# A change to a kernel

A Trainium2 kernel in raw Bass. Each change is traced through the code before it is run; then its result is given, and at the end why.

## The inputs

From the reference program:

~~~python
kernel_name = 'mk_xattn_seq_d4_seqx_r8_248a11'
~~~

The reference program's inputs, by name, type and shape:

~~~text
x: float32 [8, 128, 128]
ctx_2048: float32 [8, 128, 256]
mask_S_fk1: float32 [128]
mask_S_fk0: float32 [128]
L0_xattn_wq: float32 [128, 128]
L0_xattn_wk: float32 [256, 32]
L0_xattn_wv: float32 [256, 32]
L0_xattn_wo: float32 [128, 128]
L0_xattn_norm_w: float32 [128]
L1_xattn_Wq: float32 [128, 1024]
L1_xattn_Wk: float32 [256, 1024]
L1_xattn_Wv: float32 [256, 1024]
L1_xattn_Wo: float32 [1024, 128]
L1_xattn_bo: float32 [128]
L1_xattn_token_indices_A: int32 [2]
L1_xattn_token_indices_B: int32 [2]
L2_xattn_Wq: float32 [128, 1024]
L2_xattn_Wk: float32 [256, 1024]
L2_xattn_Wv: float32 [256, 1024]
L2_xattn_Wo: float32 [1024, 128]
L2_xattn_bo: float32 [128]
L2_xattn_token_indices_A: int32 [2]
L2_xattn_token_indices_B: int32 [2]
L3_xattn_wq: float32 [128, 128]
L3_xattn_wk: float32 [256, 32]
L3_xattn_wv: float32 [256, 32]
L3_xattn_wo: float32 [128, 128]
L3_xattn_norm_w: float32 [128]
~~~

## The kernel

This version passes the check below.

~~~python
from contextlib import ExitStack
import numpy as np
import concourse.bass as bass
from concourse import mybir
ALU = mybir.AluOpType
ACT = mybir.ActivationFunctionType
F32 = mybir.dt.float32
F32R = mybir.dt.float32r
I32 = mybir.dt.int32
P = 128
B, T, C = 8, 128, 128
S, CT = 128, 256
HEADS = 16
WIDE_D, NARROW_D = 64, 8
KV_HEADS = 4
REP = HEADS // KV_HEADS
INNER = HEADS * WIDE_D
SUPPRESS = 20.0
NARROW_SCALE = float(1.0 / np.sqrt(np.float32(NARROW_D)))
EPS = 1e-5
CC = CT // P
IC = INNER // P
BANK = 512
PAIRS = B // 2
PAIR = 2 * S
NARROW = (0, 3)
LAYER_MASKS = 2 * 2
HUGE = 3.0e38
KV_C = KV_HEADS * NARROW_D
PART = KV_HEADS * NARROW_D
STACK = 3 * PART
NQ, NO = 0, 2 * REP * STACK
NARROW_COLS = NO + 2 * C
NK, NV = 0, 2 * CC * STACK
NARROW_KV = NV + 2 * CC * KV_C
PIECE = CC * BANK
WQ, WO = 0, INNER
QO_COLS = INNER + IC * C
ROWS = [(2 * turn + p, l) for turn in range(2) for l in range(4) for p in range(2)]
JOBS = [(l, 2 * p + b) for p, l in ROWS for b in range(2)]
NJOBS = len(JOBS)
NARROW_JOBS = [n for n, (l, b) in enumerate(JOBS) if l in NARROW]
WIDE_ROWS = [(p, l) for p, l in ROWS if l not in NARROW]
NARROW_ROWS = [(p, l) for p, l in ROWS if l in NARROW]
KV_RING = 3
KD_RING = 2
PROBS_RING = 3
PROBST_RING = 3
FILLS = {
    -1: ["kn0.0"],
    0: ["vn0"], 1: ["k0.0", "kn1.0"], 2: ["k0.1", "k0.2"], 3: ["k0.3", "v0.0"], 4: ["vn1", "v0.1"],
    5: ["v0.2", "bias"], 6: ["v0.3", "k1.0"], 7: ["k1.1", "k1.2"],
    8: ["k1.3"], 9: ["v1.0"], 10: ["v1.1", "kn0.3"], 11: ["v1.2", "vn2"], 12: ["v1.3", "k2.0"], 13: ["k2.1"],
    14: ["k2.2"], 15: ["k2.3", "v2.0"], 16: ["v2.1", "k3.0"], 17: ["k3.1"], 18: ["v2.2", "k3.2"], 19: ["v2.3"],
    20: ["k3.3"], 21: ["v3.0"], 22: ["v3.1"], 23: ["v3.2", "kn1.3"],
    24: ["v3.3"], 25: ["k4.0", "kn2.0"], 26: ["k4.1", "vn3"], 27: ["k4.2"], 28: ["k4.3"], 29: ["v4.0", "kn3.0"],
    30: ["v4.1", "v4.2"], 31: ["v4.3"], 32: ["k5.0", "k5.1"], 33: ["k5.2"], 34: ["k5.3", "v5.0"], 35: ["v5.1"],
    36: ["v5.2", "v5.3"], 37: ["k6.0"], 38: ["k6.1", "k6.2"], 39: ["k6.3", "v6.0"],
    41: ["v6.1"], 43: ["kn2.3", "v6.2"], 44: ["v6.3"], 45: ["k7.0"], 46: ["k7.1"], 47: ["k7.2"], 48: ["k7.3"],
    50: ["v7.0"], 52: ["v7.1"], 53: ["kn3.3"], 54: ["v7.2"], 55: ["v7.3"],
}
FILL_ORDER = [name for t in sorted(FILLS) for name in FILLS[t]]
LAST_FILL = max(FILLS)
KN_ORDER = [name for name in FILL_ORDER if name.startswith("kn")]
def fill_bank(name):
    return FILL_ORDER.index(name) % 2
def fill_count(name):
    return FILL_ORDER.index(name) // 2 + 1
def job(n):
    return JOBS[n] if 0 <= n < NJOBS else (None, None)
def is_narrow(n):
    return 0 <= n < NJOBS and JOBS[n][0] in NARROW
def is_wide(n):
    return 0 <= n < NJOBS and JOBS[n][0] not in NARROW
def uses(n, h):
    return sum(2 if is_wide(m) else 1 for m in range(n)) + (h + 1 if is_wide(n) else 1)
def scores_bank(o):
    return "fill" if o >= LAST_FILL + 2 and o % 2 == 1 else "scores"
def previous_scores(o):
    return next((m for m in range(o - 1, -1, -1) if scores_bank(m) == scores_bank(o)), None)
def query_half(n):
    return 2 * n - 3 if n >= 2 and is_narrow(n - 1) else 2 * n - 2
def narrow_index(n):
    return NARROW_JOBS.index(n)
def build(nc, xT, ctxT, narrow_w, narrow_kv, kv_w, qo_w, small, tokens, outT):
    with ExitStack() as ctx:
        def sb(name, shape, dt=F32):
            return ctx.enter_context(nc.sbuf_tensor(name, shape, dt))
        def sem(name):
            return ctx.enter_context(nc.semaphore(name))
        def pair(name):
            return [sem(f"{name}_{i}") for i in range(2)]
        def bank(name):
            return ctx.enter_context(nc.psum_tensor(name, [P, BANK], F32))
        scores_ps = [bank(f"scores_ps{i}") for i in range(2)]
        pt_ps = [bank(f"pt_ps{i}") for i in range(2)]
        fill_ps = [bank(f"fill_ps{i}") for i in range(2)]
        v_ps, q_ps = bank("v_ps"), bank("q_ps")
        banks = {"scores": scores_ps, "fill": fill_ps}
        y_ps, ms_ps = v_ps[:, 0:T], v_ps[:, T:T + 2]
        wn = sb("wn", [P, NARROW_COLS])
        wn_hi = sb("wn_hi", [P, NARROW_KV], F32R)
        wn_lo = sb("wn_lo", [P, NARROW_KV], F32R)
        w_qo = sb("w_qo", [P, 2, QO_COLS])
        w_hi = sb("w_hi", [P, 8, PIECE], F32R)
        w_lo = sb("w_lo", [P, 8, PIECE], F32R)
        smalls = sb("smalls", [P, P + REP + 4 + 2 + 1])
        identity = smalls[:, 0:P]
        rep_mask = smalls[:, P:P + REP]
        vec = smalls[:, P + REP:P + REP + 4]
        mask = smalls[:, P + REP + 4:P + REP + 6]
        key_index = smalls[:, P + REP + 6:]
        tok_i = sb("tok_i", [P, LAYER_MASKS, 2], I32)
        tok_f = sb("tok_f", [P, LAYER_MASKS, 4])
        suppress = sb("suppress", [P, 2])
        col_bias = sb("col_bias", [P, 2, S])
        no_bias = sb("no_bias", [P, 1])
        mean_w = sb("mean_w", [P, P])
        half_power = sb("half_power", [P, 1])
        x = sb("x", [P, B, T])
        x_sq = sb("x_sq", [P, 2, T])
        rms = sb("rms", [P, 2])
        inv_rms = sb("inv_rms", [P, 2])
        c_hi = sb("c_hi", [P, PAIRS, CC, PAIR], F32R)
        c_lo = sb("c_lo", [P, PAIRS, CC, PAIR], F32R)
        kT = sb("kT", [P, KV_RING, IC, PAIR])
        v = sb("v", [P, KV_RING, 2, INNER])
        kn_raw = sb("kn_raw", [P, 2, PAIR])
        kn = sb("kn", [P, 2, PAIR], F32R)
        kd = sb("kd", [P, KD_RING, KV_HEADS, S], F32R)
        vn = sb("vn", [P, B, 2, KV_C])
        v_narrow = sb("v_narrow", [P, 2, KV_HEADS * (PART + NARROW_D)])
        qT = sb("qT", [P, IC, T])
        qn = sb("qn", [P, 2, REP, T], F32R)
        oT = sb("oT", [P, IC, T])
        probs = sb("probs", [P, PROBS_RING, 2, BANK])
        probsT = sb("probsT", [P, PROBST_RING, 2, BANK])
        negmax = sb("negmax", [P, 2, 2, 4])
        rowsum = sb("rowsum", [P, 2, 2, 4])
        inv = sb("inv", [P, 2, 2, 4])
        keys_space = [kT[:, i].rearrange("p c t -> p (c t)") for i in range(KV_RING)]
        values_space = [v[:, i].rearrange("p b i -> p (b i)") for i in range(KV_RING)]
        PIECE_SPACE = [keys_space[1], keys_space[1], keys_space[2], keys_space[2],
                       values_space[1], values_space[1], keys_space[2], keys_space[2]]
        piece_in = [PIECE_SPACE[i][:, i % 2 * PIECE:(i % 2 + 1) * PIECE] for i in range(8)]
        CONTEXT_SPACE = [values_space[0], values_space[0], values_space[2], values_space[2]]
        c_in = [CONTEXT_SPACE[p][:, p % 2 * CC * PAIR:(p % 2 + 1) * CC * PAIR].rearrange("p (c t) -> p c t", c=CC)
                for p in range(PAIRS)]
        wn_in = oT[:].rearrange("p c t -> p (c t)")[:, 0:NARROW_KV]
        scratch = qT[:].rearrange("p c t -> p (c t)")
        diagonals = scratch[:, 0:2 * 2 * S].rearrange("p (j s) -> p j s", j=4)
        hits = sb("hits", [P, 2, 2])
        only_a = sb("only_a", [P, 2])
        tokens_loaded, smalls_loaded, qo_loaded = sem("tokens_loaded"), sem("smalls_loaded"), pair("qo_loaded")
        narrow_q_loaded, narrow_o_loaded, narrow_kv_loaded = (
            pair("narrow_q_loaded"), sem("narrow_o_loaded"), sem("narrow_kv_loaded"))
        x_loaded = [sem(f"x_loaded_{p}") for p in range(2)]
        c_loaded = [sem(f"c_loaded_{p}") for p in range(PAIRS)]
        piece_loaded = [sem(f"piece_loaded_{i}") for i in range(8)]
        narrow_hi, narrow_lo, norms_folded = sem("narrow_hi"), sem("narrow_lo"), sem("norms_folded")
        piece_hi = sem("piece_hi")
        piece_lo = [sem("piece_lo_0"), sem("piece_lo_1"), sem("piece_lo_2")]
        c_rounded, c_split = sem("c_rounded"), sem("c_split")
        rest_rounded, rest_split = sem("rest_rounded"), sem("rest_split")
        ones_made, zeros_made, setup_step, diagonals_made, bias_made = (
            sem("ones_made"), sem("zeros_made"), sem("setup_step"), sem("diagonals_made"), sem("bias_made"))
        sq_ready, rms_out, rms_made = sem("sq_ready"), sem("rms_out"), sem("rms_made")
        fill_full, fill_read = pair("fill_full"), pair("fill_read")
        kn_rounded, kn_split, kd_made, vn_made = sem("kn_rounded"), sem("kn_split"), sem("kd_made"), sem("vn_made")
        q_full, q_read, ms_full = sem("q_full"), sem("q_read"), sem("ms_full")
        qn_hi_made, qn_lo_made = sem("qn_hi_made"), sem("qn_lo_made")
        scores_full, scores_read = pair("scores_full"), pair("scores_read")
        exps_made, inv_made, probs_made = pair("exps_made"), pair("inv_made"), pair("probs_made")
        pt_full, pt_read = pair("pt_full"), pair("pt_read")
        v_full, v_read = sem("v_full"), sem("v_read")
        y_full, y_read = sem("y_full"), sem("y_read")
        out_stored = sem("out_stored")
        HALVES = [(n, h) for n in range(NJOBS + 2) for h in range(2)]
        def valid(o):
            return 0 <= o < 2 * NJOBS
        def scalar_copy(o):
            return valid(o) and is_narrow(o // 2)
        block = ctx.enter_context(nc.Block())
        @block.sync
        def _(sp):
            def piece(i):
                sp.dma_start(piece_in[i], kv_w[:, i]).then_inc(piece_loaded[i], 16)
            def context(p):
                sp.dma_start(c_in[p], ctxT[:, :, p * PAIR:(p + 1) * PAIR]).then_inc(c_loaded[p], 16)
            def narrow_q(n):
                cols = slice(NQ + n * REP * STACK, NQ + (n + 1) * REP * STACK)
                sp.dma_start(wn[:, cols], narrow_w[:, cols]).then_inc(narrow_q_loaded[n], 16)
            context(0)
            narrow_q(0)
            sp.dma_start(x[:, 0:2], xT[:, 0:2 * T].rearrange("c (b t) -> c b t", b=2)).then_inc(x_loaded[0], 16)
            piece(0)
            piece(1)
            context(1)
            sp.dma_start(wn[:, NO:], narrow_w[:, NO:]).then_inc(narrow_o_loaded, 16)
            narrow_q(1)
            piece(2)
            piece(3)
            sp.dma_start(x[:, 2:], xT[:, 2 * T:].rearrange("c (b t) -> c b t", b=B - 2)).then_inc(x_loaded[1], 16)
            sp.dma_start(w_qo[:, 0], qo_w[:, 0]).then_inc(qo_loaded[0], 16)
            piece(4)
            piece(5)
            context(2)
            context(3)
            for i in range(6, 8):
                sp.wait_ge(piece_lo[0], 4)
                piece(i)
            sp.dma_start(w_qo[:, 1], qo_w[:, 1]).then_inc(qo_loaded[1], 16)
            for n in range(NJOBS):
                l, b = job(n)
                if l == 3:
                    sp.wait_ge(y_read, n + 1)
                    sp.dma_start(outT[:, b * T:(b + 1) * T], x[:, b, :]).then_inc(out_stored, 16)
            sp.wait_ge(out_stored, 16 * B)
        @block.gpsimd
        def _(pool):
            def split_context(p):
                if p > 1:
                    pool.wait_ge(c_loaded[p], 16)
                    nc.gpsimd.tensor_copy(c_hi[:, p], c_in[p]).then_inc(rest_rounded, 1)
                pool.wait_ge(rest_rounded, p)
                nc.gpsimd.tensor_tensor(c_lo[:, p], c_in[p], c_hi[:, p].bitcast(F32),
                                        ALU.subtract).then_inc(rest_split, 1)
            def split_keys(name):
                i = KN_ORDER.index(name)
                pool.wait_ge(fill_read[fill_bank(name)], fill_count(name))
                nc.gpsimd.tensor_copy(kn[0:STACK, i % 2], kn_raw[0:STACK, i % 2]).then_inc(kn_rounded, 1)
                pool.wait_ge(kn_rounded, i + 1)
                low = slice(2 * PART, STACK)
                nc.gpsimd.tensor_tensor(kn[low, i % 2], kn_raw[low, i % 2], kn[low, i % 2].bitcast(F32), ALU.subtract
                                        ).then_inc(kn_split, 1)
            def diagonal_keys(n):
                l, b = job(n)
                i, order = narrow_index(n), KN_ORDER.index(f"kn{b // 2}.{l}")
                pool.wait_ge(kn_split, order + 1)
                if i >= KD_RING:
                    pool.wait_ge(scores_full[1], 2 * NARROW_JOBS[i - KD_RING] + 2)
                keys = kn[0:STACK, order % 2, b % 2 * S:(b % 2 + 1) * S].bitcast(F32)
                shape = [STACK, KV_HEADS, S]
                nc.gpsimd.tensor_tensor(kd[0:STACK, i % KD_RING], keys.unsqueeze(1).broadcast_to(shape),
                                        rep_mask[0:STACK].unsqueeze(2).broadcast_to(shape), ALU.mult).then_inc(kd_made, 1)
            def narrow_values(n):
                l, b = job(n)
                i, name = narrow_index(n), f"vn{b // 2}"
                pool.wait_ge(fill_read[fill_bank(name)], fill_count(name))
                if i >= 2:
                    m = NARROW_JOBS[i - 2]
                    pool.wait_ge(v_full, uses(m, 1))
                place = v_narrow[:, i % 2].rearrange("p (g s) -> p g s", g=KV_HEADS)[:, :, 0:NARROW_D]
                values = vn[:, b, NARROW.index(l)].rearrange("p (g d) -> p g d", g=KV_HEADS)
                nc.gpsimd.tensor_copy(place, values).then_inc(vn_made, 1)
            def inverse_root(n):
                pool.wait_ge(rms_out, narrow_index(n) + 1)
                nc.gpsimd.tensor_tensor(inv_rms[:, n % 2:n % 2 + 1], rms[:, n % 2:n % 2 + 1], half_power[:],
                                        ALU.pow).then_inc(rms_made, 1)
            def square(n):
                l, b = job(n)
                if l == 0:
                    pool.wait_ge(x_loaded[0 if b < 2 else 1], 16)
                else:
                    pool.wait_ge(y_read, JOBS.index((2, b)) + 1)
                if narrow_index(n) >= 2:
                    pool.wait_ge(ms_full, narrow_index(n) - 1)
                nc.gpsimd.tensor_tensor(x_sq[:, n % 2, :], x[:, b, :], x[:, b, :], ALU.mult).then_inc(sq_ready, 1)
            def normalise(o, side):
                pool.wait_ge(inv_made[side], o + 1)
                p4 = probs[:, o % PROBS_RING, side, :].rearrange("p (h k) -> p h k", h=4)
                nc.gpsimd.tensor_tensor(
                    p4, p4, inv[:, o % 2, side, :].unsqueeze(2).broadcast_to([P, 4, S]), ALU.mult,
                ).then_inc(probs_made[side], 1)
            def split_piece(i):
                pool.wait_ge(piece_hi, i + 1)
                nc.gpsimd.tensor_tensor(w_lo[:, i], piece_in[i], w_hi[:, i].bitcast(F32),
                                        ALU.subtract).then_inc(piece_lo[1], 1)
            def keys_half(n):
                return {0: None, 1: None, 2: 1}.get(n, 2 * n - 4)
            def half(o):
                if valid(o):
                    normalise(o, 0)
                    normalise(o, 1)
                for n in NARROW_JOBS:
                    if o == 2 * n - 2 and n > 0:
                        inverse_root(n)
                    if o == 2 * n - 4 and n >= 2:
                        square(n)
                    if o == keys_half(n):
                        if job(n)[1] % 2 == 0:
                            split_keys(f"kn{job(n)[1] // 2}.{job(n)[0]}")
                        diagonal_keys(n)
                    if o == 2 * n:
                        narrow_values(n)
                if o in (3, 4):
                    split_piece(o + 1)
                if o == 9:
                    split_context(2)
                if o == 10:
                    split_context(3)
            nc.gpsimd.memset(half_power[:], -0.5)
            nc.gpsimd.memset(mean_w[:], 1.0 / C).then_inc(ones_made, 1)
            nc.gpsimd.memset(v_narrow[:], 0.0).then_inc(zeros_made, 1)
            pool.wait_ge(zeros_made, 1)
            square(0)
            pool.wait_ge(smalls_loaded, 16)
            diagonal_keys(0)
            inverse_root(0)
            square(1)
            diagonal_keys(1)
            split_context(1)
            for n, h in HALVES:
                half(2 * n + h)
        @block.scalar
        def _(act):
            def round_piece(i):
                act.wait_ge(piece_loaded[i], 16)
                nc.scalar.activation(w_hi[:, i], piece_in[i], ACT.Copy).then_inc(piece_hi, 1)
            def fill_out(name):
                bank, count = fill_bank(name), fill_count(name)
                source = fill_ps[bank]
                act.wait_ge(fill_full[bank], count)
                if name.startswith("kn"):
                    i = KN_ORDER.index(name)
                    if i == 0:
                        nc.scalar.activation(kn[0:STACK, 0], source[0:STACK, 0:PAIR], ACT.Copy).then_inc(kn_rounded, 1)
                        return
                    if i >= 2:
                        before = KN_ORDER[i - 2]
                        last = max(n for n, (l, b) in enumerate(JOBS) if f"kn{b // 2}.{l}" == before)
                        act.wait_ge(kd_made, narrow_index(last) + 1)
                    nc.scalar.activation(kn_raw[0:STACK, i % 2], source[0:STACK, 0:PAIR], ACT.Copy).then_inc(fill_read[bank], 1)
                    return
                if name.startswith("vn"):
                    p = int(name[2])
                    nc.scalar.activation(vn[:, 2 * p:2 * p + 2].rearrange("p b l c -> p (b l c)"),
                                         source[:, 0:2 * 2 * KV_C], ACT.Copy).then_inc(fill_read[bank], 1)
                    return
                f, m = int(name[1]), int(name[3])
                if m == 0 and f == 0 and name[0] == "v":
                    act.wait_ge(rest_split, 1)
                if m == 0 and f == 1:
                    act.wait_ge(*((piece_lo[0], 2) if name[0] == "k" else (piece_lo[1], 2)))
                if m == 0 and f == 2:
                    act.wait_ge(*((piece_lo[2], 2) if name[0] == "k" else (rest_split, 3)))
                if name[0] == "k":
                    dst = kT[:, f % KV_RING, 2 * m:2 * m + 2, :].rearrange("p c t -> p (c t)")
                else:
                    dst = v[:, f % KV_RING, m // 2, m % 2 * BANK:(m % 2 + 1) * BANK]
                nc.scalar.activation(dst, source[:], ACT.Copy).then_inc(fill_read[bank], 1)
            def wide_queries(n, h):
                if n == 4:
                    act.wait_ge(bias_made, 1)
                act.wait_ge(q_full, uses(n, h))
                nc.scalar.activation(qT[:, 4 * h:4 * h + 4, :], q_ps[:].rearrange("p (c t) -> p c t", c=4),
                                     ACT.Copy, scale=-WIDE_D ** -0.5).then_inc(q_read, 1)
            def exponentials(o, side):
                act.wait_ge(scores_read[side], o + 1)
                for q in range(4):
                    e = probs[:, o % PROBS_RING, side, q * S:(q + 1) * S]
                    last = nc.scalar.activation(e, e, ACT.Exp, scale=-1.0, bias=negmax[:, o % 2, side, q:q + 1],
                                                accum_out=rowsum[:, o % 2, side, q:q + 1])
                last.then_inc(exps_made[side], 1)
            def half(n, h):
                o = 2 * n + h
                if h == 0 and is_wide(n):
                    wide_queries(n, 1)
                if h == 1 and is_wide(n + 1):
                    wide_queries(n + 1, 0)
                for name in FILLS.get(o - 1, [])[1:]:
                    if name != "bias":
                        fill_out(name)
                if valid(o):
                    exponentials(o, 0)
                if scalar_copy(o - 2):
                    act.wait_ge(pt_full[1], o - 1)
                    nc.scalar.activation(probsT[:, (o - 2) % PROBST_RING, 1, :], pt_ps[1][:], ACT.Copy).then_inc(pt_read[1], 1)
                if valid(o):
                    exponentials(o, 1)
                for name in FILLS.get(o, [])[:1]:
                    fill_out(name)
                if o in (0, 1):
                    round_piece(o + 2)
                if 3 <= o <= 6:
                    round_piece(o + 1)
            act.dma_start(smalls[:], small).then_inc(smalls_loaded, 16)
            act.dma_start(wn_in, narrow_kv).then_inc(narrow_kv_loaded, 16)
            act.dma_start(tok_i[:].rearrange("p l t -> p (l t)"), tokens.broadcast_to([P, 2 * LAYER_MASKS])
                          ).then_inc(tokens_loaded, 16)
            act.wait_ge(narrow_kv_loaded, 16)
            nc.scalar.activation(wn_hi[:], wn_in, ACT.Copy).then_inc(narrow_hi, 1)
            act.wait_ge(c_loaded[0], 16)
            nc.scalar.activation(c_hi[:, 0], c_in[0], ACT.Copy).then_inc(c_rounded, 1)
            fill_out("kn0.0")
            round_piece(0)
            round_piece(1)
            act.wait_ge(c_loaded[1], 16)
            nc.scalar.activation(c_hi[:, 1], c_in[1], ACT.Copy).then_inc(rest_rounded, 1)
            for n, h in HALVES:
                half(n, h)
        @block.vector
        def _(dve):
            steps = [0]
            def setup(ins):
                steps[0] += 1
                ins.then_inc(setup_step, 1)
                dve.wait_ge(setup_step, steps[0])
            def norm_weights(n):
                dve.wait_ge(narrow_q_loaded[n], 16)
                wq = wn[:, NQ + n * REP * STACK:NQ + (n + 1) * REP * STACK]
                nc.vector.tensor_scalar(wq, wq, vec[:, n:n + 1], None, ALU.mult).then_inc(norms_folded, 1)
            def match_tokens():
                dve.wait_ge(tokens_loaded, 16)
                setup(nc.vector.tensor_copy(tok_f[:, :, 0:2], tok_i[:]))
                setup(nc.vector.tensor_scalar(tok_f[:, :, 2:4], tok_f[:, :, 0:2], float(S), None, ALU.add))
                setup(nc.vector.tensor_scalar(tok_f[:], tok_f[:], key_index, None, ALU.is_equal))
                setup(nc.vector.tensor_reduce(hits[:].rearrange("p l m -> p (l m)"), tok_f[:], mybir.AxisListType.X, ALU.max))
                setup(nc.vector.tensor_scalar(only_a[:], hits[:, :, 1], -1.0, 1.0, ALU.mult, ALU.add))
                setup(nc.vector.tensor_tensor(only_a[:], only_a[:], hits[:, :, 0], ALU.mult))
                for j in range(4):
                    on = hits[:, j, 1:2] if j < 2 else only_a[:, j - 2:j - 1]
                    nc.vector.tensor_scalar(diagonals[:, j, :], identity, on, None, ALU.mult).then_inc(diagonals_made, 1)
            def column_bias():
                bank = fill_bank("bias")
                setup(nc.vector.tensor_scalar(suppress[:], mask, -SUPPRESS * C, SUPPRESS * C, ALU.mult, ALU.add))
                dve.wait_ge(fill_full[bank], fill_count("bias"))
                columns = fill_ps[bank][:].rearrange("p (j s) -> p j s", j=4)
                setup(nc.vector.tensor_scalar(col_bias[:], columns[:, 0:2], suppress[:, 1:2], None, ALU.mult))
                setup(nc.vector.scalar_tensor_tensor(
                    out=col_bias[:], in0=columns[:, 2:4], scalar=suppress[:, 0:1], in1=col_bias[:],
                    op0=ALU.mult, op1=ALU.add))
                dve.sem_inc(fill_read[bank], 1)
                dve.sem_inc(bias_made, 1)
            def split_piece(i):
                dve.wait_ge(piece_hi, i + 1)
                nc.vector.tensor_tensor(w_lo[:, i], piece_in[i], w_hi[:, i].bitcast(F32),
                                        ALU.subtract).then_inc(piece_lo[0 if i < 4 else 2], 1)
            def first_keys_rest():
                dve.wait_ge(kn_rounded, 1)
                low = slice(2 * PART, STACK)
                nc.vector.tensor_tensor(kn[low, 0], fill_ps[fill_bank("kn0.0")][low, 0:PAIR], kn[low, 0].bitcast(F32),
                                        ALU.subtract).then_inc(kn_split, 1)
                dve.wait_ge(kn_split, 1)
                dve.sem_inc(fill_read[fill_bank("kn0.0")], 1)
            def mean_out(n):
                dve.wait_ge(ms_full, narrow_index(n) + 1)
                nc.vector.tensor_scalar(rms[:, n % 2:n % 2 + 1], ms_ps[:, 0:1], EPS, None, ALU.add
                                        ).then_inc(rms_out, 1)
            def narrow_queries(n):
                use = narrow_index(n) + 1
                dve.wait_ge(q_full, uses(n, 0))
                all_parts = qn[0:STACK, n % 2].rearrange("p r t -> p (r t)")
                nc.vector.tensor_scalar(all_parts, q_ps[0:STACK, :], -NARROW_SCALE, None, ALU.mult).then_inc(qn_hi_made, 1)
                dve.wait_ge(qn_hi_made, use)
                low = slice(PART, 2 * PART)
                rest = qn[low, n % 2].rearrange("p r t -> p (r t)")
                nc.vector.scalar_tensor_tensor(
                    out=rest, in0=q_ps[low, :], scalar=-NARROW_SCALE, in1=rest.bitcast(F32),
                    op0=ALU.mult, op1=ALU.subtract).then_inc(qn_lo_made, 1)
                dve.wait_ge(qn_lo_made, use)
                dve.sem_inc(q_read, 1)
            def scores_out(o, side):
                n, h = o // 2, o % 2
                l, b = job(n)
                bias = no_bias[:].broadcast_to([P, S]) if l in NARROW else col_bias[:, l - 1, :]
                scale = inv_rms[:, n % 2:n % 2 + 1] if l in NARROW else 1.0
                if l in NARROW and h == 0 and side == 0:
                    dve.wait_ge(rms_made, narrow_index(n) + 1)
                dve.wait_ge(scores_full[side], o + 1)
                for q in range(4):
                    cols = slice(q * S, (q + 1) * S)
                    last = nc.vector.tensor_tensor_reduce(
                        out=probs[:, o % PROBS_RING, side, cols], in0=banks[scores_bank(o)][side][:, cols], in1=bias, scale=scale,
                        scalar=HUGE, op0=ALU.add, op1=ALU.min, accum_out=negmax[:, o % 2, side, q:q + 1])
                last.then_inc(scores_read[side], 1)
            def inverse_sums(o, side):
                dve.wait_ge(exps_made[side], o + 1)
                nc.vector.reciprocal(inv[:, o % 2, side, :], rowsum[:, o % 2, side, :]).then_inc(inv_made[side], 1)
            def transposes_out(o, side):
                dve.wait_ge(pt_full[side], o + 1)
                nc.vector.tensor_copy(probsT[:, o % PROBST_RING, side, :], pt_ps[side][:]).then_inc(pt_read[side], 1)
            def outputs_out(n, h):
                dve.wait_ge(v_full, uses(n, h))
                if is_narrow(n):
                    nc.vector.tensor_copy(oT[:, 0, :], v_ps[:, 0:T]).then_inc(v_read, 1)
                else:
                    nc.vector.tensor_copy(oT[:, 4 * h:4 * h + 4, :], v_ps[:].rearrange("p (c q) -> p c q", c=4)
                                          ).then_inc(v_read, 1)
            def add_input(n):
                l, b = job(n)
                dve.wait_ge(y_full, n + 1)
                if l in NARROW:
                    ins = nc.vector.tensor_tensor(x[:, b, :], y_ps, x[:, b, :], ALU.add)
                else:
                    ins = nc.vector.scalar_tensor_tensor(out=x[:, b, :], in0=y_ps, scalar=vec[:, l + 1:l + 2],
                                                         in1=x[:, b, :], op0=ALU.add, op1=ALU.add)
                ins.then_inc(y_read, 1)
            def half(n, h):
                o = 2 * n + h
                if h == 1 and n >= 2:
                    add_input(n - 2)
                if h == 1 and is_narrow(n + 1):
                    mean_out(n + 1)
                if valid(o):
                    scores_out(o, 0)
                if valid(o - 1):
                    inverse_sums(o - 1, 1)
                if valid(o):
                    scores_out(o, 1)
                if valid(o - 3) and (h == 0 or is_wide(n - 1)):
                    outputs_out((o - 3) // 2, (o - 3) % 2)
                for m in NARROW_JOBS:
                    if m > 0 and query_half(m) == o - 1:
                        narrow_queries(m)
                if valid(o - 2):
                    transposes_out(o - 2, 0)
                    if not scalar_copy(o - 2):
                        transposes_out(o - 2, 1)
                if o == 0:
                    split_piece(0)
                if valid(o):
                    inverse_sums(o, 0)
                if o in (0, 1, 2):
                    split_piece(o + 1)
                if o == 3:
                    match_tokens()
                if o == 4:
                    norm_weights(1)
                if o == 5:
                    column_bias()
                if o in (6, 7):
                    split_piece(o)
            nc.vector.memset(no_bias[:], 0.0)
            dve.wait_ge(smalls_loaded, 16)
            norm_weights(0)
            dve.wait_ge(narrow_hi, 1)
            nc.vector.tensor_tensor(wn_lo[:], wn_in, wn_hi[:].bitcast(F32), ALU.subtract).then_inc(narrow_lo, 1)
            first_keys_rest()
            mean_out(0)
            narrow_queries(0)
            dve.wait_ge(c_rounded, 1)
            nc.vector.tensor_tensor(c_lo[:, 0], c_in[0], c_hi[:, 0].bitcast(F32), ALU.subtract).then_inc(c_split, 1)
            for n, h in HALVES:
                half(n, h)
        @block.tensor
        def _(pe):
            def three(out, stationary, moving):
                for n, ((a_hi, a_lo), (b_hi, b_lo)) in enumerate(zip(stationary, moving)):
                    nc.tensor.matmul(out, a_hi, b_hi, start=(n == 0), stop=False)
                    nc.tensor.matmul(out, a_lo, b_hi, start=False, stop=False)
                    last = nc.tensor.matmul(out, a_hi, b_lo, start=False, stop=(n == len(moving) - 1))
                return last
            def narrow_parts(first, cols):
                return wn_hi[:, first:first + cols], wn_lo[:, first:first + cols]
            def piece_parts(i, first, cols):
                return w_hi[:, i, first:first + cols], w_lo[:, i, first:first + cols]
            def context_split(p):
                if p == 0:
                    pe.wait_ge(c_split, 1)
                else:
                    pe.wait_ge(rest_split, p)
            def piece_split(i):
                if i < 4:
                    pe.wait_ge(piece_lo[0], i + 1)
                else:
                    pe.wait_ge(piece_lo[i // 2 - 1], i % 2 + 1)
            def project_context(name):
                bank, count = fill_bank(name), fill_count(name)
                out = fill_ps[bank]
                if count > 1:
                    pe.wait_ge(fill_read[bank], count - 1)
                if name == "kn0.0":
                    pe.wait_ge(narrow_kv_loaded, 16)
                    pe.wait_ge(c_loaded[0], 16)
                    for c in range(CC):
                        last = nc.tensor.matmul(out[0:STACK, 0:PAIR], wn_in[:, NK + c * STACK:NK + (c + 1) * STACK], c_in[0][:, c, :],
                                                start=(c == 0), stop=(c == CC - 1))
                elif name == "bias":
                    pe.wait_ge(diagonals_made, 4)
                    last = nc.tensor.matmul(out[:], mean_w[:], diagonals.rearrange("p j s -> p (j s)"), start=True, stop=True)
                elif name.startswith("kn"):
                    p, n = int(name[2]), NARROW.index(int(name[4]))
                    context_split(p)
                    pe.wait_ge(narrow_lo, 1)
                    last = three(out[0:STACK, 0:PAIR], [narrow_parts(NK + (n * CC + c) * STACK, STACK) for c in range(CC)],
                                 [(c_hi[:, p, c, :], c_lo[:, p, c, :]) for c in range(CC)])
                elif name.startswith("vn"):
                    p = int(name[2])
                    context_split(p)
                    pe.wait_ge(narrow_lo, 1)
                    for b in range(2):
                        keys = slice(b * S, (b + 1) * S)
                        last = three(out[:, b * 2 * KV_C:(b + 1) * 2 * KV_C],
                                     [(c_hi[:, p, c, keys], c_lo[:, p, c, keys]) for c in range(CC)],
                                     [narrow_parts(NV + c * 2 * KV_C, 2 * KV_C) for c in range(CC)])
                else:
                    f, m = int(name[1]), int(name[3])
                    p, l = WIDE_ROWS[f]
                    context_split(p)
                    first = 4 * (l - 1)
                    if name[0] == "k":
                        piece_split(first + m // 2)
                        for n in range(2):
                            chunk = 2 * m + n
                            last = three(out[:, n * PAIR:(n + 1) * PAIR],
                                         [piece_parts(first + chunk // 4, c * BANK + chunk % 4 * P, P)
                                          for c in range(CC)],
                                         [(c_hi[:, p, c, :], c_lo[:, p, c, :]) for c in range(CC)])
                    else:
                        b, n = m // 2, m % 2
                        piece_split(first + 2 + n)
                        keys = slice(b * S, (b + 1) * S)
                        last = three(out[:], [(c_hi[:, p, c, keys], c_lo[:, p, c, keys]) for c in range(CC)],
                                     [piece_parts(first + 2 + n, c * BANK, BANK) for c in range(CC)])
                last.then_inc(fill_full[bank], 1)
            def queries(n, h):
                l, b = job(n)
                if n > 0:
                    pe.wait_ge(q_read, uses(n, h) - 1)
                if l in NARROW:
                    if l == 0:
                        pe.wait_ge(x_loaded[0 if b < 2 else 1], 16)
                    else:
                        pe.wait_ge(y_read, JOBS.index((2, b)) + 1)
                        pe.wait_ge(norms_folded, 2)
                    for r in range(REP):
                        first = NQ + (NARROW.index(l) * REP + r) * STACK
                        last = nc.tensor.matmul(q_ps[0:STACK, r * T:(r + 1) * T], wn[:, first:first + STACK], x[:, b, :],
                                                start=True, stop=True)
                    last.then_inc(q_full, 1)
                    return
                pe.wait_ge(qo_loaded[l - 1], 16)
                pe.wait_ge(y_read, JOBS.index((l - 1, b)) + 1)
                for c in range(4):
                    first = WQ + (4 * h + c) * P
                    last = nc.tensor.matmul(q_ps[:, c * T:(c + 1) * T], w_qo[:, l - 1, first:first + P], x[:, b, :],
                                            start=True, stop=True)
                last.then_inc(q_full, 1)
            def mean_squares(n):
                pe.wait_ge(sq_ready, narrow_index(n) + 1)
                if n >= 3:
                    pe.wait_ge(v_read, uses(n - 3, 1))
                if n > 0 and is_narrow(n - 1):
                    pe.wait_ge(rms_out, narrow_index(n - 1) + 1)
                nc.tensor.matmul(ms_ps, x_sq[:, n % 2, :], mean_w[:, 0:2], start=True, stop=True).then_inc(ms_full, 1)
            def scores(n, h):
                o = 2 * n + h
                l, b = job(n)
                out, m = banks[scores_bank(o)], previous_scores(o)
                if m is None and o > 0:
                    for i in range(2):
                        pe.wait_ge(fill_read[i], len(FILL_ORDER[i::2]))
                if m is not None:
                    for side in range(2):
                        pe.wait_ge(scores_read[side], m + 1)
                if l in NARROW:
                    i = narrow_index(n)
                    pe.wait_ge(kd_made, i + 1)
                    pe.wait_ge(qn_lo_made, i + 1)
                    keys = kd[0:STACK, i % KD_RING].rearrange("p g k -> p (g k)")
                    for side in range(2):
                        nc.tensor.matmul(out[side][:], qn[0:STACK, n % 2, 2 * h + side, :], keys, start=True, stop=True
                                         ).then_inc(scores_full[side], 1)
                    return
                pe.wait_ge(q_read, uses(n, h))
                f = WIDE_ROWS.index((b // 2, l))
                for m in (2 * h, 2 * h + 1):
                    pe.wait_ge(fill_read[fill_bank(f"k{f}.{m}")], fill_count(f"k{f}.{m}"))
                for c in range(4):
                    for side in range(2):
                        rows = slice(side * WIDE_D, (side + 1) * WIDE_D)
                        last = nc.tensor.matmul(out[side][:, c * S:(c + 1) * S], qT[rows, 4 * h + c, :],
                                                kT[rows, f % KV_RING, 4 * h + c, b % 2 * S:(b % 2 + 1) * S],
                                                start=True, stop=True)
                        if c == 3:
                            last.then_inc(scores_full[side], 1)
            def transpose_probs(o):
                for side in range(2):
                    pe.wait_ge(probs_made[side], o + 1)
                    if o > 0:
                        pe.wait_ge(pt_read[side], o)
                    for q in range(4):
                        cols = slice(q * S, (q + 1) * S)
                        last = nc.tensor.transpose(pt_ps[side][:, cols], probs[:, o % PROBS_RING, side, cols], identity)
                    last.then_inc(pt_full[side], 1)
            def weighted_values(n, h):
                o = 2 * n + h
                l, b = job(n)
                if l in NARROW and h == 0:
                    return
                if n > 0:
                    pe.wait_ge(v_read, uses(n, h) - 1)
                if n > 0 and (h == 0 or l in NARROW):
                    pe.wait_ge(y_read, n)
                if is_narrow((o + 4) // 2):
                    pe.wait_ge(rms_out, narrow_index((o + 4) // 2) + 1)
                for side in range(2):
                    pe.wait_ge(pt_read[side], o + 1)
                if l in NARROW:
                    i = narrow_index(n)
                    pe.wait_ge(vn_made, i + 1)
                    for g in range(KV_HEADS):
                        for r in range(REP):
                            last = nc.tensor.matmul(v_ps[PART * r:PART * (r + 1), 0:T],
                                                    v_narrow[:, i % 2, PART * g:PART * (g + 1)],
                                                    probsT[:, (o - 1 + r // 2) % PROBST_RING, r % 2, g * T:(g + 1) * T], start=(g == 0),
                                                    stop=(g == KV_HEADS - 1))
                    last.then_inc(v_full, 1)
                    return
                f = WIDE_ROWS.index((b // 2, l))
                name = f"v{f}.{2 * (b % 2) + h}"
                pe.wait_ge(fill_read[fill_bank(name)], fill_count(name))
                for c in range(4):
                    for side in range(2):
                        head = 8 * h + 2 * c + side
                        last = nc.tensor.matmul(
                            v_ps[side * WIDE_D:(side + 1) * WIDE_D, c * T:(c + 1) * T],
                            v[:, f % KV_RING, b % 2, head * WIDE_D:(head + 1) * WIDE_D],
                            probsT[:, o % PROBST_RING, side, c * T:(c + 1) * T], start=True, stop=True)
                last.then_inc(v_full, 1)
            def output_projection(n):
                l, b = job(n)
                pe.wait_ge(v_read, uses(n, 1))
                if n == 0:
                    pe.wait_ge(narrow_o_loaded, 16)
                for c in range(1 if l in NARROW else IC):
                    if l in NARROW:
                        first = NO + NARROW.index(l) * C
                        w = wn[:, first:first + C]
                    else:
                        first = WO + c * C
                        w = w_qo[:, l - 1, first:first + C]
                    last = nc.tensor.matmul(y_ps, w, oT[:, c, :], start=(c == 0),
                                            stop=(c == (1 if l in NARROW else IC) - 1))
                last.then_inc(y_full, 1)
            def half(n, h):
                o = 2 * n + h
                if valid(o):
                    scores(n, h)
                if valid(o - 3) and is_wide((o - 3) // 2):
                    weighted_values((o - 3) // 2, (o - 3) % 2)
                if valid(o - 2):
                    transpose_probs(o - 2)
                if valid(o - 3) and is_narrow((o - 3) // 2):
                    weighted_values((o - 3) // 2, (o - 3) % 2)
                for name in FILLS.get(o, []):
                    project_context(name)
                for m in NARROW_JOBS:
                    if m > 0 and query_half(m) == o:
                        queries(m, 0)
                if is_wide(n + 1):
                    queries(n + 1, h)
                if h == 0 and is_narrow(n + 1):
                    mean_squares(n + 1)
                if h == 0 and n >= 2:
                    output_projection(n - 2)
            def warm_up(count):
                for _ in range(count):
                    nc.tensor.matmul(pt_ps[0][:, 0:T], mean_w[:], mean_w[:], start=True, stop=True)
            pe.wait_ge(ones_made, 1)
            warm_up(9)
            project_context("kn0.0")
            warm_up(2)
            pe.wait_ge(norms_folded, 1)
            queries(0, 0)
            mean_squares(0)
            warm_up(6)
            for n, h in HALVES:
                half(n, h)
def kernel(**inputs):
    from concourse import bacc
    from concourse.bass_utils import run_bass_kernel_spmd
    a = {k: np.ascontiguousarray(x) for k, x in inputs.items()}
    def chunks(w):
        return w.reshape(-1, P, w.shape[1]).transpose(1, 0, 2).reshape(P, -1)
    def narrow_keys(w):
        return chunks(np.tile(w, (1, 3)))
    def narrow_queries(w):
        w = w.reshape(C, KV_HEADS, REP, NARROW_D).transpose(0, 2, 1, 3).reshape(C, REP, PART)
        return np.tile(w, (1, 1, 3)).reshape(C, REP * STACK)
    def narrow_outputs(w):
        return w.reshape(KV_HEADS, REP, NARROW_D, C).transpose(1, 0, 2, 3).reshape(C, C)
    def pieces(w):
        return w.reshape(CC, P, 2, BANK).transpose(1, 2, 0, 3).reshape(P, 2, PIECE)
    narrow_w = np.concatenate([narrow_queries(a[f"L{l}_xattn_wq"]) for l in NARROW]
                              + [narrow_outputs(a[f"L{l}_xattn_wo"]) for l in NARROW], axis=1)
    narrow_kv = np.concatenate(
        [narrow_keys(a[f"L{l}_xattn_wk"]) for l in NARROW]
        + [chunks(np.concatenate([a[f"L{l}_xattn_wv"] for l in NARROW], axis=1))], axis=1)
    kv_w = np.concatenate([pieces(a[f"L{l}_xattn_{w}"]) for l in (1, 2) for w in ("Wk", "Wv")], axis=1)
    qo_w = np.stack([np.concatenate([chunks(a[f"L{l}_xattn_{w}"]) for w in ("Wq", "Wo")], axis=1) for l in (1, 2)],
                    axis=1)
    vectors = [a[name] for name in ("L0_xattn_norm_w", "L3_xattn_norm_w", "L1_xattn_bo", "L2_xattn_bo",
                                    "mask_S_fk1", "mask_S_fk0")]
    tokens = np.concatenate([a[f"L{l}_xattn_token_indices_{m}"] for l in (1, 2) for m in "AB"])[None, :]
    if tokens.dtype.itemsize == 8:
        tokens = tokens.view(np.int32)[:, ::2]
    row = np.arange(P)
    constants = np.concatenate([np.eye(P), row[:, None] // NARROW_D % REP == np.arange(REP)], axis=1)
    arrays = {
        "xT": a["x"].reshape(B * T, C).T,
        "ctxT": a["ctx_2048"].reshape(B * S, CC, P).transpose(2, 1, 0),
        "narrow_w": narrow_w, "narrow_kv": narrow_kv, "kv_w": kv_w, "qo_w": qo_w,
        "small": np.concatenate([constants.astype(np.float32), np.stack(vectors, axis=1),
                                 row[:, None].astype(np.float32)], axis=1),
        "tokens": tokens,
    }
    nc = bacc.Bacc("TRN2", target_bir_lowering=False, num_devices=1)
    arrays = {f"in_{k}": np.ascontiguousarray(x) for k, x in arrays.items()}
    args = [nc.dram_tensor(k, x.shape, mybir.dt.from_np(x.dtype), kind="ExternalInput").ap()
            for k, x in arrays.items()]
    args.append(nc.dram_tensor("outT", (C, B * T), F32, kind="ExternalOutput").ap())
    build(nc, *args)
    r = run_bass_kernel_spmd(nc, [arrays], core_ids=[0])
    return np.ascontiguousarray(r.results[0]["outT"].T).reshape(B, T, C)
~~~

## The check

Each version is built for the chip and then run in the instruction-level simulator with its race detector on. The run must end, and the outputs must be finite and agree with the reference within bounds. A version can fail by a data race, a semaphore race, a deadlock, NaN or inf, wrong values, a read of memory that it has not written, or a refusal by the build. The simulator fills memory that was never written with NaN and refuses most reads of bytes that still belong to an earlier tile.

## Change 1, to the kernel above

~~~diff
--- before.py
+++ after.py
@@ -175,6 +175,7 @@
         v_full, v_read = sem("v_full"), sem("v_read")
         y_full, y_read = sem("y_full"), sem("y_read")
         out_stored = sem("out_stored")
+        LAST = 2 * NJOBS - 1
         HALVES = [(n, h) for n in range(NJOBS + 2) for h in range(2)]
         def valid(o):
             return 0 <= o < 2 * NJOBS
@@ -281,7 +282,8 @@
             def half(o):
                 if valid(o):
                     normalise(o, 0)
-                    normalise(o, 1)
+                    if o != LAST:
+                        normalise(o, 1)
                 for n in NARROW_JOBS:
                     if o == 2 * n - 2 and n > 0:
                         inverse_root(n)
@@ -480,10 +482,17 @@
             def transposes_out(o, side):
                 dve.wait_ge(pt_full[side], o + 1)
                 nc.vector.tensor_copy(probsT[:, o % PROBST_RING, side, :], pt_ps[side][:]).then_inc(pt_read[side], 1)
+            def normalise(o, side):
+                dve.wait_ge(inv_made[side], o + 1)
+                p4 = probs[:, o % PROBS_RING, side, :].rearrange("p (h k) -> p h k", h=4)
+                nc.vector.tensor_tensor(
+                    p4, p4, inv[:, o % 2, side, :].unsqueeze(2).broadcast_to([P, 4, S]), ALU.mult,
+                ).then_inc(probs_made[side], 1)
             def outputs_out(n, h):
                 dve.wait_ge(v_full, uses(n, h))
                 if is_narrow(n):
-                    nc.vector.tensor_copy(oT[:, 0, :], v_ps[:, 0:T]).then_inc(v_read, 1)
+                    source = q_ps if n == NJOBS - 1 else v_ps
+                    nc.vector.tensor_copy(oT[:, 0, :], source[:, 0:T]).then_inc(v_read, 1)
                 else:
                     nc.vector.tensor_copy(oT[:, 4 * h:4 * h + 4, :], v_ps[:].rearrange("p (c q) -> p c q", c=4)
                                           ).then_inc(v_read, 1)
@@ -504,8 +513,12 @@
                     mean_out(n + 1)
                 if valid(o):
                     scores_out(o, 0)
+                if o - 1 == LAST:
+                    transposes_out(o - 2, 0)
                 if valid(o - 1):
                     inverse_sums(o - 1, 1)
+                if o - 1 == LAST:
+                    normalise(LAST, 1)
                 if valid(o):
                     scores_out(o, 1)
                 if valid(o - 3) and (h == 0 or is_wide(n - 1)):
@@ -514,7 +527,8 @@
                     if m > 0 and query_half(m) == o - 1:
                         narrow_queries(m)
                 if valid(o - 2):
-                    transposes_out(o - 2, 0)
+                    if o - 1 != LAST:
+                        transposes_out(o - 2, 0)
                     if not scalar_copy(o - 2):
                         transposes_out(o - 2, 1)
                 if o == 0:
@@ -675,8 +689,8 @@
                                                 start=True, stop=True)
                         if c == 3:
                             last.then_inc(scores_full[side], 1)
-            def transpose_probs(o):
-                for side in range(2):
+            def transpose_probs(o, sides=range(2)):
+                for side in sides:
                     pe.wait_ge(probs_made[side], o + 1)
                     if o > 0:
                         pe.wait_ge(pt_read[side], o)
@@ -719,9 +733,27 @@
                             v[:, f % KV_RING, b % 2, head * WIDE_D:(head + 1) * WIDE_D],
                             probsT[:, o % PROBST_RING, side, c * T:(c + 1) * T], start=True, stop=True)
                 last.then_inc(v_full, 1)
+            def last_values(h):
+                n = NJOBS - 1
+                i, o = narrow_index(n), 2 * n + h
+                if h == 0:
+                    pe.wait_ge(q_read, uses(n, 0))
+                    pe.wait_ge(vn_made, i + 1)
+                for side in range(2):
+                    pe.wait_ge(pt_read[side], o + 1)
+                for g in range(KV_HEADS):
+                    for r in (2 * h, 2 * h + 1):
+                        last = nc.tensor.matmul(q_ps[PART * r:PART * (r + 1), 0:T],
+                                                v_narrow[:, i % 2, PART * g:PART * (g + 1)],
+                                                probsT[:, o % PROBST_RING, r % 2, g * T:(g + 1) * T], start=(g == 0),
+                                                stop=(g == KV_HEADS - 1))
+                if h == 1:
+                    last.then_inc(v_full, 1)
             def output_projection(n):
                 l, b = job(n)
                 pe.wait_ge(v_read, uses(n, 1))
+                if n == NJOBS - 1:
+                    pe.wait_ge(y_read, n)
                 if n == 0:
                     pe.wait_ge(narrow_o_loaded, 16)
                 for c in range(1 if l in NARROW else IC):
@@ -766,8 +798,16 @@
             queries(0, 0)
             mean_squares(0)
             warm_up(6)
-            for n, h in HALVES:
+            for n, h in HALVES[:-4]:
                 half(n, h)
+            transpose_probs(LAST - 1)
+            weighted_values(NJOBS - 2, 1)
+            transpose_probs(LAST, [0])
+            last_values(0)
+            transpose_probs(LAST, [1])
+            output_projection(NJOBS - 2)
+            last_values(1)
+            output_projection(NJOBS - 1)
 def kernel(**inputs):
     from concourse import bacc
     from concourse.bass_utils import run_bass_kernel_spmd
~~~

### Trace

1. Hunks in order.
 - `LAST = 2 * NJOBS - 1`. There are 16 rows and two batches each, so NJOBS = 32 and LAST = 63. Jobs 28 to 31 are layer 3, narrow.
 - Pool `half`: `normalise(o, 1)` is skipped at o = 63.
 - DVE: a new `normalise` uses `probs`, `inv`, `inv_made[side]` and `probs_made[side]`.
 - DVE `outputs_out`: job 31 reads `q_ps` instead of `v_ps`.
 - DVE `half`, at o = 64: `transposes_out(62, 0)` moves ahead of `inverse_sums(63, 1)`, and `normalise(63, 1)` is added after that.
 - PE: `transpose_probs` takes `sides`; `last_values(h)` is new, in `q_ps`; `output_projection(31)` gains `pe.wait_ge(y_read, n)`; the PE loop ends at o = 63 and eight calls follow.

2. Does the new PE tail keep all the work? HALVES has 68 entries, and `[:-4]` ends with n = 31.
 - The old o = 64 did `transpose_probs(62)`, `weighted_values(30, 1)` and `output_projection(30)`.
 - The old o = 65 did `transpose_probs(63)`. The old o = 66 did `weighted_values(31, 1)` and `output_projection(31)`.
 - No fill or query is keyed above o = 63, since FILLS ends at 55. Each call reappears, with the last values split in two.

3. Indices in `last_values`. The old line read slot `(o - 1 + r // 2) % 3` with o = 63: r = 0, 1 from 62 and r = 2, 3 from 63. The new one has o = 62 for h = 0 and 63 for h = 1, with side `r % 2`, so slots are 2 and 0 as before. Slot 0 was also used by o = 60, which `weighted_values(30, 1)` reads. That call precedes `transpose_probs(63, [0])` on PE, and the Trainium skill's TensorE page says matmuls complete in program order, so `pt_full[0]` = 64 follows those reads.

4. Is `q_ps` free, and does splitting its groups harm them? Uses before job 31 are 16 wide × 2 plus 15 narrow = 47, so `q_read >= uses(31, 0)` is 48, the last increment of `narrow_queries(31)`. Each r writes 32 partitions, one quadrant, with `start=(g == 0)`. The Trainium skill's PSUM page gives the cleared region as bank × written quadrants, so the four groups do not clear each other. No other user of `q_ps` falls between the halves.

5. Counts on v and y.
 - `weighted_values(30, 1)` brings `v_full` to 47; DVE at o = 64 copies it and makes `v_read` 47, which `output_projection(30)` awaits.
 - `last_values(1)` makes `v_full` 48 = `uses(31, 1)`. DVE at o = 66 then reads `q_ps` and overwrites `oT[:, 0]`; `output_projection(30)`, its previous reader, is earlier on PE than that increment.
 - `output_projection(31)` waits for `v_read` 48 and `y_read` 31. The second waits for `add_input(30)` to finish with `y_ps`, since no values call now waits for `y_read` 31.

6. Deadlock across engines at the end.
 - DVE at o = 64 waits for `pt_full[0] >= 63` from `transpose_probs(62)`, which needs only earlier work: `inverse_sums(62, 1)` is at DVE o = 63.
 - PE `transpose_probs(63, [0])` needs `pt_read[0]` 63, given by that early copy. `last_values(0)` needs `pt_read[1]` 63, given by the ACT copy at its o = 64.
 - `transpose_probs(63, [1])` needs `probs_made[1]` 64. DVE at o = 65 waits for `y_full` 31, then copies side 0; ACT at o = 65 copies side 1; `last_values(1)` gets 64 on both. The chain ends.

7. Operands of the DVE `normalise`: two SBUF inputs starting at partition 0 and an SBUF output, which is legal. It waits for `inv_made[1] >= 64`, set by its own engine's `inverse_sums(63, 1)`; that wait orders the read of `inv`. The exponentials are ordered through `exps_made[1]`.

8. `probs_made[1]` now has two incrementing engines: Pool for o = 0 to 62 (values 1 to 63) and DVE for o = 63. Is Pool's 63rd increment ordered before the DVE one? PE's line is `pe.wait_ge(probs_made[side], o + 1)`, and for o = 62, side 1 it waits for 63.
 - DVE's waits before the new increment: `transposes_out(62, 0)` waits for `pt_full[0] >= 63`. PE runs side 0 first: wait `probs_made[0] >= 63`, four transposes, increment `pt_full[0]`; only then does it wait for `probs_made[1] >= 63`. So this proves Pool's `normalise(62, 0)` finished, not `normalise(62, 1)`, which Pool issues after it.
 - `inverse_sums(63, 1)` waits for `exps_made[1] >= 64`. ACT at o = 63 first waited for `pt_full[1] >= 62`, the copy of o = 61. That covers Pool's 62nd increment on side 1 and no more.
 - `exponentials(63, 1)` also needs `scores_read[1]` 64, from DVE itself. Slot 63 % 3 = 0 differs from slot 62 % 3 = 2, so the ring adds no edge to `normalise(62, 1)`.
 - `rms_made` and `vn_made` carry nothing past these points on Pool.

9. Consequence: with `probs_made[1]` at 62, PE waiting for 63 can be released either by Pool's `normalise(62, 1)` or by DVE's `normalise(63, 1)`. In the second case PE transposes `probs` slot 2, side 1, while Pool still rewrites it. In time Pool probably has a good head start, as `inv_made[1]` 63 comes early in DVE's o = 63, but no wait enforces it.

10. Does another shared counter look the same? `pt_read[1]` is raised by ACT for narrow jobs and DVE for wide ones. At a changeover, o = 7 to 8, DVE waits for `pt_full[1] >= 9`, which PE raises only after `pt_read[1] >= 8`. That edge orders the two increments. The new sharing lacks its equivalent, because the early copy is side 0 while the shared counter is side 1.

11. Forecast. Indices, counts, banks and progress hold. What remains is the handover of `probs_made[1]` from Pool to DVE, where PE's wait for 63 can be met by either engine's increment. The missing edge exists on every schedule, so the detector should report it even when the timing is lucky. The data race on slot 2 and wrong values are only consequences of the same hole. A semaphore race is expected first.

Verdict before the run: it fails with a semaphore race (chance of passing: 17 in 100).

### Result

The version failed with a semaphore race.

~~~text
SemaphoreRace: DVE (I-2960) increments semaphore 163:probs_made_1 from 63 to 64 and is not ordered after PE (I-6512)'s wait for it >= 63, which can be met by Pool (I-557) (incremented it to 63) and also by this update: on hardware the wait may pass after either.
~~~

## Trying a fix

Step 8 of the trace found this: DVE (I-2960) is `normalise(LAST, 1)` raising `probs_made_1` from 63 to 64, Pool (I-557) is `normalise(62, 1)`, and PE (I-6512) waits for 63. DVE must first wait for Pool's 63rd increment.

~~~diff
--- before.py
+++ after.py
@@ -484,4 +484,5 @@
                 nc.vector.tensor_copy(probsT[:, o % PROBST_RING, side, :], pt_ps[side][:]).then_inc(pt_read[side], 1)
             def normalise(o, side):
+                dve.wait_ge(probs_made[side], o)
                 dve.wait_ge(inv_made[side], o + 1)
                 p4 = probs[:, o % PROBS_RING, side, :].rearrange("p (h k) -> p h k", h=4)
~~~

At o = 63 the new wait asks for 63, which only Pool's increments can supply, so the DVE increment follows every increment that PE's wait counts. Pool's `normalise(62, 1)` needs `inv_made[1]` 63, made earlier on DVE at o = 63, so no cycle forms. `outputs_out(30, 1)` stands behind the wait but Pool does not depend on it. The remaining risk is another hidden race in the rearranged tail; the counts there hold. Chance of passing: 92 in 100.

The patched version passed the check.

The patched version passed. It cures the fault: the added line supplies the missing edge, and the change's split stays whole. "DVE must first wait" is too strong, since a separate semaphore would also do. The wait gives up some overlap: the multiply of `normalise(LAST, 1)` can no longer start while Pool is still in `normalise(62, 1)`. `outputs_out(30, 1)` loses nothing by it, since it waits for `v_full` 47, and PE reaches `weighted_values(30, 1)` only after its own wait for `probs_made[1]` 63. No run tested the other hunks alone, and the patched version was not run on a chip.

## Why change 1 failed

The rule that decides the case: an increment that a `wait_ge` did not count is safe when it is ordered after that wait, or after the increments that the wait counted; ordered after neither, it races if the wait can also be met by it in place of a counted one. The message states the first half, and the passing run bears out the second. Before the change, Pool made all 64 increments of `probs_made[1]` itself, in its own order.

A chip could be harmed: the Trainium skill's architecture page says engines run in parallel and synchronize only through semaphores.

The trace in hindsight. The forecast was right. Step 8 decided it, by counting Pool's increments and following DVE's waits back through PE and ACT. Step 9 drew the right ambiguity; the message shows the schedule in which Pool supplied the 63 and DVE made it 64, agreeing with the guess of a head start for Pool. Rechecked: 47 earlier `q_ps` uses, `v_read` 47 and 48, slots 2 and 0, and the `pt_read[1]` handover at 8. One sentence of step 8 is false: `vn_made` does go past that point on Pool, since `narrow_values(31)` runs at o = 62 after `normalise(62, 1)`. The conclusion stands, because only PE waits for that increment, in `last_values(0)`, after its own wait for 63, and no DVE wait ahead of `normalise(LAST, 1)` depends on it. The patched version keeps the `q_ps` split, the early side 0 copy and the rearranged PE tail, so the check accepts them together; its run showed no second fault.

To carry over. When one iteration of a producer moves to another engine but keeps the old semaphore, check that the new increment is ordered after every earlier wait on that semaphore, for the same side, or after the increments those waits count; otherwise add that wait or give it a semaphore of its own.
